# Attention scores issued as head pairs on the two 64-row halves of the PE array, with a shared key tile, new PSUM bank counts and a paired stream schedule

A Trainium2 kernel in raw Bass, reviewed for correctness before it was run.

## The reference

~~~python
import numpy as np
import jax
import jax.numpy as jnp
def _softmax(x, axis=-1):
    return jax.nn.softmax(x, axis=axis)
def _gelu(x):
    return jax.nn.gelu(x, approximate=True)
def _silu(x):
    return jax.nn.silu(x)
def _sigmoid(x):
    return jax.nn.sigmoid(x)
def _layernorm(x, axis=-1, eps=1e-05):
    m = jnp.mean(x, axis=axis, keepdims=True)
    v = jnp.var(x, axis=axis, keepdims=True)
    return (x - m) / jnp.sqrt(v + eps)
def _scatter_add(tgt, idx, src, axis=0):
    return tgt.at[idx].add(src)
def _segment_sum(src, seg, n):
    return jax.ops.segment_sum(src, seg, n)
kernel_name = 'mk_recurrent_d1_jaxref_r8_442af5'
def setup_inputs(seed: int=0):
    np.random.seed(seed)
    _w = jnp.asarray
    def _L0_attn_setup():
        import jax, jax.numpy as jnp
        import numpy as np
        B, T, D = (1, 256, 512)
        H, G = (32, 8)
        HD = D // H
        REP = H // G
        KV_DIM = 2 * HD * G
        key = jax.random.key(seed)
        k0, k1, k2, k3 = jax.random.split(key, 4)
        x = jax.random.normal(k0, (B, T, D), dtype=jnp.float32)
        Wq = jax.random.normal(k1, (D, D), dtype=jnp.float32) * 0.02
        Wkv = jax.random.normal(k2, (D, KV_DIM), dtype=jnp.float32) * 0.02
        Wo = jax.random.normal(k3, (D, D), dtype=jnp.float32) * 0.02
        bo = jnp.zeros((D,), dtype=jnp.float32)
        return {'x': x, 'Wq': Wq, 'Wkv': Wkv, 'Wo': Wo, 'bo': bo}
    _L0_attn_in = _L0_attn_setup()
    def _L0_ffn_setup():
        import jax, jax.numpy as jnp
        import numpy as np
        D_MODEL = 512
        D_HIDDEN = 1376
        RANK = 16
        BATCH, SEQ = (2, 256)
        def _matmul_lora(x, w, a, b, scale=1.0):
            out = jnp.einsum('bsd,hd->bsh', x, w)
            out = out + jnp.einsum('bsr,hr->bsh', jnp.einsum('bsd,rd->bsr', x, a), b) * scale
            return out
        key = jax.random.key(seed)
        ks = jax.random.split(key, 10)
        s = 0.02
        return {'x': jax.random.normal(ks[0], (BATCH, SEQ, D_MODEL), jnp.float32), 'gate_w': jax.random.normal(ks[1], (D_HIDDEN, D_MODEL), jnp.float32) * s, 'up_w': jax.random.normal(ks[2], (D_HIDDEN, D_MODEL), jnp.float32) * s, 'down_w': jax.random.normal(ks[3], (D_MODEL, D_HIDDEN), jnp.float32) * s, 'gate_a': jax.random.normal(ks[4], (RANK, D_MODEL), jnp.float32) * s, 'gate_b': jax.random.normal(ks[5], (D_HIDDEN, RANK), jnp.float32) * s, 'up_a': jax.random.normal(ks[6], (RANK, D_MODEL), jnp.float32) * s, 'up_b': jax.random.normal(ks[7], (D_HIDDEN, RANK), jnp.float32) * s, 'down_a': jax.random.normal(ks[8], (RANK, D_HIDDEN), jnp.float32) * s, 'down_b': jax.random.normal(ks[9], (D_MODEL, RANK), jnp.float32) * s}
    _L0_ffn_in = _L0_ffn_setup()
    _d = {'L0_attn_x': _L0_attn_in['x'], 'L0_attn_Wq': _L0_attn_in['Wq'], 'L0_attn_Wkv': _L0_attn_in['Wkv'], 'L0_attn_Wo': _L0_attn_in['Wo'], 'L0_attn_bo': _L0_attn_in['bo'], 'L0_ffn_gate_w': _L0_ffn_in['gate_w'], 'L0_ffn_up_w': _L0_ffn_in['up_w'], 'L0_ffn_down_w': _L0_ffn_in['down_w'], 'L0_ffn_gate_a': _L0_ffn_in['gate_a'], 'L0_ffn_gate_b': _L0_ffn_in['gate_b'], 'L0_ffn_up_a': _L0_ffn_in['up_a'], 'L0_ffn_up_b': _L0_ffn_in['up_b'], 'L0_ffn_down_a': _L0_ffn_in['down_a'], 'L0_ffn_down_b': _L0_ffn_in['down_b']}
    _x0 = _d['L0_attn_x']
    _d['L0_attn_x'] = jax.random.normal(jax.random.fold_in(jax.random.key(seed), 1), (2, 1024, 512), dtype=_x0.dtype)
    del _x0
    return _d
def reference(L0_attn_x, L0_attn_Wq, L0_attn_Wkv, L0_attn_Wo, L0_attn_bo, L0_ffn_gate_w, L0_ffn_up_w, L0_ffn_down_w, L0_ffn_gate_a, L0_ffn_gate_b, L0_ffn_up_a, L0_ffn_up_b, L0_ffn_down_a, L0_ffn_down_b):
    def _L0_attn_ref(x, Wq, Wkv, Wo, bo):
        import jax, jax.numpy as jnp
        import numpy as np
        B, T, D = (1, 256, 512)
        H, G = (32, 8)
        HD = D // H
        REP = H // G
        KV_DIM = 2 * HD * G
        b, t, d = x.shape
        q = jnp.dot(x, Wq).reshape(b, t, H, HD).transpose(0, 2, 1, 3)
        kv = jnp.dot(x, Wkv).reshape(b, t, G, 2, HD).transpose(2, 3, 0, 1, 4)
        k, v = (kv[:, 0], kv[:, 1])
        k = jnp.broadcast_to(k[:, :, None], (G, b, REP, t, HD)).reshape(b, H, t, HD)
        v = jnp.broadcast_to(v[:, :, None], (G, b, REP, t, HD)).reshape(b, H, t, HD)
        scores = jnp.einsum('bhqd,bhkd->bhqk', q, k)
        causal = jnp.triu(jnp.ones((t, t), dtype=bool), 1)
        scores = jnp.where(causal[None, None], -jnp.inf, scores)
        weights = jax.nn.softmax(scores * (1.0 / HD ** 0.5), axis=-1)
        ctx = jnp.einsum('bhqk,bhkd->bhqd', weights, v)
        ctx = ctx.transpose(0, 2, 1, 3).reshape(b, t, d)
        return jnp.dot(ctx, Wo) + bo
    def _L0_ffn_ref(x, gate_w, up_w, down_w, gate_a, gate_b, up_a, up_b, down_a, down_b):
        import jax, jax.numpy as jnp
        import numpy as np
        D_MODEL = 512
        D_HIDDEN = 1376
        RANK = 16
        BATCH, SEQ = (2, 256)
        def _matmul_lora(x, w, a, b, scale=1.0):
            out = jnp.einsum('bsd,hd->bsh', x, w)
            out = out + jnp.einsum('bsr,hr->bsh', jnp.einsum('bsd,rd->bsr', x, a), b) * scale
            return out
        gate = _matmul_lora(x, gate_w, gate_a, gate_b)
        up = _matmul_lora(x, up_w, up_a, up_b)
        hidden = jax.nn.silu(gate) * up
        out = _matmul_lora(hidden, down_w, down_a, down_b)
        return out
    x = L0_attn_x
    xn = _layernorm(x, axis=-1)
    s = _L0_attn_ref(xn, L0_attn_Wq, L0_attn_Wkv, L0_attn_Wo, L0_attn_bo)
    g = _silu(_L0_ffn_ref(xn, L0_ffn_gate_w, L0_ffn_up_w, L0_ffn_down_w, L0_ffn_gate_a, L0_ffn_gate_b, L0_ffn_up_a, L0_ffn_up_b, L0_ffn_down_a, L0_ffn_down_b))
    x = x + s * g
    return x
_drawn_inputs = setup_inputs
def setup_inputs(seed=0):
    import zlib
    import numpy as np
    out = dict(_drawn_inputs(seed))
    spreads = {'L0_attn_bo': (0.0, 0.8)}
    factors = {'L0_attn_Wq': 8.0,
     'L0_attn_Wkv': 8.0,
     'L0_attn_Wo': 8.0,
     'L0_ffn_gate_w': 8.0,
     'L0_ffn_up_w': 8.0,
     'L0_ffn_down_w': 8.0,
     'L0_ffn_gate_a': 8.0,
     'L0_ffn_gate_b': 8.0,
     'L0_ffn_up_a': 8.0,
     'L0_ffn_up_b': 8.0,
     'L0_ffn_down_a': 8.0,
     'L0_ffn_down_b': 8.0}
    for name, (base, spread) in spreads.items():
        noise = np.random.default_rng([zlib.crc32(name.encode()), seed]).standard_normal(out[name].shape)
        drawn = base * np.exp(spread * noise) if base else spread * noise
        out[name] = jnp.asarray(drawn.astype(out[name].dtype))
    for name, factor in factors.items():
        out[name] = (out[name] * factor).astype(out[name].dtype)
    return out
~~~

## The kernel before

This version passed the check below.

Parts that the change does not touch are left out, as marked.

~~~python
from contextlib import ExitStack
import concourse.bass as bass
from concourse import mybir
F32 = mybir.dt.float32
F32R = mybir.dt.float32r
BF16 = mybir.dt.bfloat16
ACT = mybir.ActivationFunctionType
ALU = mybir.AluOpType
AX = mybir.AxisListType
P = 128
C = 512
LOWEST = -3.0e38
DMA = 16
B, T, D, F, R = 2, 1024, 512, 1376, 16
H, G = 32, 8
HD, REP = D // H, H // G
TOK = B * T
KT = D // P
NCH, TT = TOK // C, C // P
NT = TOK // P
NH = -(-F // P)
rows = [min(P, F - P * h) for h in range(NH)]
FULL = F // P
NBLK = H * HD // P + 1
N = B * G
QT = T // P
ROWS = 3 * HD
AUG = ROWS + 2
BT_COLS = [512, 512, F - 1024]
JOBS = [
    [(0, 0, 512, 0)], [(1, 128, 512, 0), (3, 384, 512, 384)], [(2, 256, 512, 0)],
    [(0, 512, 1024, 0)], [(1, 512, 1024, 0)], [(2, 512, 1024, 0)], [(3, 512, 1024, 0)], [(4, 512, 1024, 0)],
    [(5, 640, 1024, 0), (7, 896, 1024, 384)], [(6, 768, 1024, 0)],
]
NJ = len(JOBS)
JOB_COLS = [max(col + q1 - q0 for _, q0, q1, col in job) for job in JOBS]
HALF = [0, 0, 0, 1, 1, 1, 1, 1, 1, 1]
HALF_END = {2: 0, 9: 1}
DIAGONAL = [[col for kt, q0, _, col in job if P * kt == q0] for job in JOBS]
MASKED = [j for j in range(NJ) if DIAGONAL[j]]
SLOTS = NJ * REP
TOGETHER = {0: [0], 2: [1, 2], 4: [3, 4], 6: [5, 6], 8: [7, 8], 9: [9]}
UNITS = [[(qt, 0, P * (qt + 1), 0, True) for qt in range(4)], []]
for _qt in range(4, QT):
    UNITS[1] += [(_qt, 0, 512, 0, False), (_qt, 512, P * (_qt - 3), 1, True)]
UNIT = [(2 * pair + odd, a, spec) for a in range(2) for pair in range(REP // 2) for spec in UNITS[a] for odd in range(2)]
NU = len(UNIT)
NU_A = REP * len(UNITS[0])
STREAM = []
for _g in range(N):
    for _w in range(NU):
        STREAM.append(("unit", NU * _g + _w))
        if _w == NU_A + 1:
            STREAM.append(("turn", 2 * _g))
        if _w == 1 and _g:
            STREAM.append(("turn", 2 * _g - 1))
STREAM.append(("turn", 2 * N - 1))
POSITION = {entry: p for p, entry in enumerate(STREAM)}
LOAD = 1
FIRST_UNIT, UNIT_SLOTS = 6, 39
CONTEXT = 2
COPY_O = [15, 3]
STORE_O = [16, 4]
INVERT = [26, 14]
STORE_INV = [27, 15]
LAST_SLOTS = 16
KEYS_BLOCK = NBLK - 1
BESIDE = [(0, 0), (1, 0), (0, 1)]
AFTER = [(1, 1), (0, 2), (1, 2), (0, 3), (1, 3)] + [(c, blk) for c in (2, 3) for blk in range(NBLK - 1)]
PROJECTED = []
# ... lines 71 to 73 left out
STEPS = dict(turn=1, proj=KT, value=TT, b_turn=1, fold=2, gate=KT, up=KT, down_fold=2, down=NH, out=KT)
def bank_order():
    for k in range(KT):
        yield "turn", 0, k
    for c in range(NCH):
        yield "proj", c, KEYS_BLOCK
        yield "value", c, 0
        if c + 1 < NCH:
            for k in range(KT):
                yield "turn", c + 1, k
            yield ("proj", *BESIDE[c])
    for c, blk in AFTER:
# ... lines 86 to 100 left out
    for t in range(NT):
        yield "down", t, 0
        if 1 <= t <= NT // 2:
            yield "out", t - 1, 0
        elif t >= NT // 2 + 2:
            yield "out", t - 2, 0
    for t in range(NT - 2, NT):
        yield "out", t, 0
KEYS = list(bank_order())
NUMBER = {key: u for u, key in enumerate(KEYS)}
TOTAL = sum(STEPS[kind] for kind, *_ in NUMBER)
LEAD = sum(STEPS[kind] for (kind, *_), u in NUMBER.items() if u <= NUMBER["proj", 1, 0])
EARLY = sum(STEPS[kind] for (kind, *_), u in NUMBER.items() if u <= NUMBER["proj", 0, 2]) - LEAD
TAIL = LAST_SLOTS + STEPS["down"] * (NT // 2 - 1) + STEPS["out"] * NT // 2
MIDDLE = TOTAL - LEAD - EARLY - TAIL
def interleave(attention, background):
    done = 0
    while done < LEAD:
        done += next(background)
    for slot, _ in enumerate(attention):
        if slot < SLOTS:
            due = LEAD - -EARLY * (slot + 1) // SLOTS
        elif slot < SLOTS * (N + 1):
            due = LEAD + EARLY + MIDDLE * (slot + 1 - SLOTS) // (SLOTS * N)
        else:
            due = LEAD + EARLY + MIDDLE + slot + 1 - SLOTS * (N + 1)
        while done < due:
            done += next(background)
    for _ in background:
        pass
def rounds():
    for i in range(-1, N + 1):
        for n in range(SLOTS if i < N else LAST_SLOTS):
            yield i, n
def stream_slots():
    weight = [150 + spec[2] for _, _, spec in UNIT]
    slots = []
    for kind, n in STREAM:
        if kind == "unit":
            g, w = divmod(n, NU)
            slot = SLOTS * g + FIRST_UNIT + UNIT_SLOTS * sum(weight[:w]) // sum(weight)
        slots.append(slot)
    return slots
STREAM_SLOT = stream_slots()
def entries_due(i, n):
    return [p for p, slot in enumerate(STREAM_SLOT) if slot == SLOTS * (i + 1) + n]
def matmul_hi_lo(pe, out, lhs_hi, lhs_lo, rhs_hi, rhs_lo, start, stop):
    pe.matmul(out, lhs_hi, rhs_hi, start=start, stop=False)
    pe.matmul(out, lhs_hi, rhs_lo, start=False, stop=False)
    return pe.matmul(out, lhs_lo, rhs_hi, start=False, stop=stop)
def layer(nc, x, Wq, Wkv, Wo, bo, gate_w, up_w, down_w, gate_a, gate_b, up_a, up_b, down_a, down_b, out):
    scratch = dict(
        q=[B, H, AUG, T], k=[G, B, 3, HD, T], v=[G, B, P, QT, HD], hid=[NH, P, TOK],
        o=[B, 2, G, P, C], r=[B, 2, H, C],
    )
    s = {n: nc.dram_tensor(f"scratch_{n}", shape, F32).ap() for n, shape in scratch.items()}
    with ExitStack() as ctx:
        def sbuf(stack, name, shape, dt=F32):
            return stack.enter_context(nc.sbuf_tensor(name, shape, dt))
        def low_in_place(stack, name, shape):
            with ExitStack() as brief:
                whole = sbuf(brief, name, shape)
            return whole, sbuf(stack, name + "_lo", shape, F32R)
        def sem(name):
            return ctx.enter_context(nc.semaphore(name))
        q = sbuf(ctx, "q", [P, 2, 2, T], F32R)
        k = sbuf(ctx, "k", [P, 2, 2, T], F32R)
        v = sbuf(ctx, "v", [P, 3, QT, 2, HD])
        prob = sbuf(ctx, "prob", [P, 3, REP, C])
        o_sb = sbuf(ctx, "o_sb", [P, 2, C])
        ident = sbuf(ctx, "ident", [P, P])
        mask = sbuf(ctx, "mask", [P, C])
        junk = sbuf(ctx, "junk", [P, 2, C], BF16)
        part = sbuf(ctx, "part_max", [P, REP, QT, 2])
        neg = sbuf(ctx, "neg_max", [P, REP, QT])
        neg_pad = sbuf(ctx, "neg_pad", [P, 2, P])
        neg_parts = neg_pad[:, :, 0:REP * QT].rearrange("p a (h j t) -> p a h j t", h=REP, j=2)
        neg_rows = sbuf(ctx, "neg_rows", [REP * QT, 2, P])
        sums = sbuf(ctx, "sums", [P, 2, C // 32])
        inv = sbuf(ctx, "inv", [P, 2, C // 32])
        ring = sbuf(ctx, "ring", [P, 8, D])
        a_low = sbuf(ctx, "a_low", [R, F])
        b_low = sbuf(ctx, "b_low", [P, 2, NH, R])
        with ExitStack() as first:
            xh = sbuf(first, "x_hi", [P, NCH, KT, C], F32R)
# ... lines 186 to 209 left out
        with ExitStack() as second:
# ... lines 211 to 217 left out
            hin, hl = low_in_place(second, "hid_in", [P, 2, NH, P])
            hh = sbuf(second, "hid_hi", [P, 2, NH, P], F32R)
            cr, cl = low_in_place(second, "ctx", [P, 3, KT, P])
            rr = sbuf(second, "inv_sums", [P, 3, KT, P])
            ch = sbuf(second, "ctx_hi", [P, 3, KT, P], F32R)
            r1 = sbuf(second, "r1", [P, D])
            xt = sbuf(second, "x_again", [P, 3, D])
        def psum(name):
            return ctx.enter_context(nc.psum_tensor(name, [P, C], F32))
        sb_ = [psum(f"s{i}") for i in range(2)]
        st = [psum(f"st{i}") for i in range(3)]
        ob = psum("o")
        bank = [psum(f"bank{i}") for i in range(2)]
        id_made = sem("id_made")
        mask_made = sem("mask_made")
        zero_made = sem("zero_made")
        const = sem("const")
        zero_stored = sem("zero_stored")
        ones_put = sem("ones_put")
        filled = sem("filled")
# ... lines 238 to 304 left out
        q_dram = s["q"].rearrange("b h r t -> (b h) r t")
        k_dram = s["k"].rearrange("g b j e t -> (g b) (j e) t")
        v_dram = s["v"].rearrange("g b p t e -> (g b) p t e")
        low_rank = ((gate_w, gate_a, gate_b), (up_w, up_a, up_b))
        def bank_of(key):
            return bank[NUMBER[key] % 2]
        def wait_filled(engine, key):
            engine.wait_ge(filled, NUMBER[key] + 1)
        def projection(c, blk):
            return PROJECTED.index((c, blk))
        def read_out(kind, a, b):
            return dict(turn=(xT_hi, KT * a + b + 1), proj=(p_lo, (kind == "proj" and projection(a, b)) + 1), value=(v_copied, a + 1),
                        b_turn=(bT_copied, a + 1), fold=(w_lo, 2 * a + b + 1), gate=(gated_done, NCH * a + b + 1),
                        up=(hid_done, NCH * a + b + 1), down_fold=(d_lo, a + 1), down=(y_done, a + 1),
                        out=(r1_done, a + 1))[kind]
        def head_rows(h, n):
            return slice(64 * (h % 2), 64 * (h % 2) + n)
        block = ctx.enter_context(nc.Block())
        @block.gpsimd
        def _(pool):
            pool.memset(prob[:, 0, 0], 0.0).then_inc(zero_made, 1)
            pool.memset(ident[:, :], 0.0).then_inc(id_made, 1)
            pool.wait_ge(id_made, 1)
            pool.affine_select(out=ident[:, :], in_=ident[:, :], compare_op=ALU.not_equal, fill=1.0, base=0,
                               pattern=[[-1, P]], channel_multiplier=1).then_inc(id_made, 1)
            pool.memset(mask[:, :], 0.0).then_inc(mask_made, 1)
            pool.wait_ge(mask_made, 1)
            pool.affine_select(out=mask[:, C - P:C], in_=mask[:, C - P:C], compare_op=ALU.is_ge, fill=LOWEST, base=0,
                               pattern=[[-1, P]], channel_multiplier=1).then_inc(mask_made, 1)
            pool.memset(o_sb[0:2, :, :], 1.0).then_inc(const, 1)
            pool.memset(k[:, :, :, :].bitcast(F32), 0.0).then_inc(const, 1)
            pool.memset(q[:, :, :, :].bitcast(F32), 0.0).then_inc(const, 1)
            pool.memset(v[:, :, :, :, :], 1.0).then_inc(const, 1)
            pool.memset(part[:, :, :, :], LOWEST).then_inc(const, 1)
            pool.memset(neg_pad[:, :, :], 0.0).then_inc(const, 1)
            def attention():
                for i, n in rounds():
                    j, h = divmod(n, REP)
                    if 0 <= i < N and h == REP - 1 and DIAGONAL[j]:
                        job = NJ * i + j
                        pool.wait_ge(exp_done, REP * (job + 1))
                        for col in DIAGONAL[j]:
                            blk = prob[:, job % 3, :, col:col + P]
                            ins = pool.affine_select(out=blk, in_=blk, compare_op=ALU.is_ge, fill=0.0, base=0,
                                                     pattern=[[0, REP], [1, P]], channel_multiplier=-1)
                        ins.then_inc(masked, 1)
                    yield
            def background():
                yield TOTAL - (STEPS["out"] + STEPS["down"]) * NT
                def add(t):
                    pool.wait_ge(c_landed[t % 3], 9 * DMA * (t // 3 + 1))
                    pool.wait_ge(r2_done, t + 1)
                    pool.tensor_tensor(ring[:, t % 8], ring[:, t % 8], xt[:, t % 3], ALU.add).then_inc(r3_done, 1)
                for t in range(NT):
                    yield STEPS["down"]
                    if 1 <= t <= NT // 2:
                        yield STEPS["out"]
                        add(t - 1)
                    elif t >= NT // 2 + 2:
                        yield STEPS["out"]
                        add(t - 2)
# ... lines 366 to 370 left out
        def _(sp):
            def load_x(c):
                if c >= 2:
                    wait_filled(sp, ("turn", c - 2, KT - 1))
                sp.dma_start(x_in[:, c % 2], x_rows[c]).then_inc(x_landed[c % 2], DMA)
            def store_projection(c, blk):
# ... lines 377 to 395 left out
            def load_raw(n):
                if n == 0:
                    wait_filled(sp, ("turn", NCH - 1, KT - 1))
                if 8 <= n < 2 * NH + 8:
                    wait_filled(sp, ("fold", *divmod(n - 8, 2)))
# ... lines 401 to 451 left out
            def background():
# ... lines 453 to 498 left out
                for t in range(NT):
# ... lines 500 to 506 left out
                    if 1 <= t <= NT // 2:
                        yield STEPS["out"]
                        store_out(t - 1)
                    elif t >= NT // 2 + 2:
                        yield STEPS["out"]
                        store_out(t - 2)
# ... lines 513 to 515 left out
            def attention():
                for i, n in rounds():
                    if n == LOAD and i + 1 < N:
# ... lines 519 to 521 left out
                            (2 * (g // G), blk), (2 * (g // G) + 1, blk), (2 * (g % 2) + 1, KEYS_BLOCK)))
                        for a in range(2):
                            sp.wait_ge(p_stored[a], 3 * DMA * len(range(a, newest + 1, 2)))
                        sp.wait_ge(v_stored, DMA * (2 * (g % 2) + 2))
                        if g < 2:
                            sp.wait_ge(zero_stored, DMA * B)
                        else:
                            sp.wait_ge(st_done, SLOTS * (g - 1))
                        for h in range(2):
                            sp.dma_start(k[head_rows(h, ROWS), g % 2, h].bitcast(F32), k_dram[g])\
                                .then_inc(loaded[g % 2][0], DMA)
                        for h in range(REP):
                            sp.dma_start(q[head_rows(h, AUG), g % 2, h // 2].bitcast(F32), q_dram[REP * g + h])\
                                .then_inc(loaded[g % 2][h // 2], DMA)
                        if g >= 3:
                            sp.wait_ge(pv_done, NJ * (g - 2))
                        sp.dma_start(v[:, g % 3, :, 0], v_dram[g]).then_inc(v_loaded[g % 3], DMA)
                    for p in entries_due(i, n):
                        kind, m = STREAM[p]
                        if kind == "turn":
                            g, a = divmod(m, 2)
                            sp.wait_ge(m_copied, m + 1)
                            for h in range(REP):
                                r0 = 64 * (h % 2) + ROWS
                                sp.dma_start(q[r0:r0 + 2, g % 2, h // 2, C * a:C * (a + 1)].bitcast(F32)
                                             .rearrange("r (a n) -> r a n", n=P),
                                             neg_rows[QT * h:QT * (h + 1), a, :]).then_inc(m_landed[a], DMA)
                    for a in range(2):
                        g = i - a
                        if 0 <= g < N:
                            if n == STORE_O[a]:
                                sp.wait_ge(o_copied, 2 * g + a + 1)
                                sp.dma_start(s["o"][g // G, a, g % G], o_sb[:, a]).then_inc(o_stored[a], DMA)
                                for h in range(REP):
                                    r0 = 32 * h + HD
                                    sp.dma_start(sums[32 * h:32 * h + 32, a],
                                                 o_sb[r0:r0 + 1, a].rearrange("o (s n) -> o s n", s=32))\
                                        .then_inc(sums_landed[a], DMA)
                            if n == STORE_INV[a]:
                                sp.wait_ge(inv_done, 2 * g + a + 1)
                                sp.dma_start(s["r"][g // G, a, REP * (g % G):REP * (g % G + 1)]
                                             .rearrange("h (s n) -> (h s) n", s=32), inv[:, a])\
                                    .then_inc(r_stored[a], DMA)
# ... lines 565 to 570 left out
            sp.dma_start(wq[:, :, :], Wq.rearrange("(k p) n -> p k n", p=P)).then_inc(wq_landed, DMA)
            sp.wait_ge(zero_made, 1)
            for b in range(B):
                sp.dma_start(s["q"][b, :, ROWS:, :].rearrange("h r (a n) -> h (r a) n", n=C), prob[:, 0, 0])\
                    .then_inc(zero_stored, DMA)
            sp.wait_ge(const, 4)
            for a in range(2):
                for h in range(2):
                    r0 = 64 * h + ROWS
                    sp.dma_start(k[r0:r0 + 2, a, h].bitcast(F32).rearrange("r (a n) -> r a n", a=2), o_sb[0:2, :, :])\
                        .then_inc(ones_put, DMA)
            for i, (_, a_, b_) in enumerate(low_rank):
                sp.dma_start(a_gu[:, i], a_).then_inc(low_landed, DMA)
                sp.dma_start(b_low[:, i, 0:FULL], b_[0:FULL * P].rearrange("(h p) r -> p h r", p=P))\
                    .then_inc(low_landed, DMA)
                sp.dma_start(b_low[0:rows[-1], i, FULL], b_[FULL * P:F]).then_inc(low_landed, DMA)
            interleave(attention(), background())
            for i in range(8):
                sp.wait_ge(out_stored[i], DMA * NT // 8)
        @block.tensor
        def _(pe):
            def take_bank(key):
                u = NUMBER[key]
                if u >= 2:
                    pe.wait_ge(*read_out(*KEYS[u - 2]))
                return bank[u % 2]
            def turn_x(c, kt):
                pe.wait_ge(xn_ready, c + 1)
                out_ = take_bank(("turn", c, kt))
                for t in range(TT):
                    mm = pe.transpose(out_[:, t * P:(t + 1) * P], x_in[:, c % 2, t, kt * P:(kt + 1) * P], ident[:, :])
                mm.then_inc(filled, 1)
                yield STEPS["turn"]
            def project(c, blk):
                pe.wait_ge(xT_lo, KT * (c + 1))
                if blk < KEYS_BLOCK:
                    pe.wait_ge(wq_lo, 1)
                else:
                    pe.wait_ge(wk_lo, 1)
                out_ = take_bank(("proj", c, blk))
                for kt in range(KT):
                    if blk < KEYS_BLOCK:
                        lh, ll = (w[:, kt, blk * P:(blk + 1) * P] for w in (wqh, wql))
                    else:
                        lh, ll = (w[:, kt].rearrange("p g e -> p (g e)") for w in (wkh, wkl))
                    mm = matmul_hi_lo(pe, out_[:, :], lh, ll, xh[:, c, kt], xl[:, c, kt], kt == 0, kt == KT - 1)
                    if kt == KT - 1:
                        mm.then_inc(filled, 1)
                    yield 1
            def value(c):
                out_ = take_bank(("value", c, 0))
                for t in range(TT):
# ... lines 623 to 625 left out
                    if t == TT - 1:
                        mm.then_inc(filled, 1)
                    yield 1
            def turn_b(n):
# ... lines 630 to 638 left out
                else:
                    pe.wait_ge(low_d_landed, 2 * DMA)
                    for kt in range(KT):
                        mm = pe.transpose(out_[0:R, kt * P:(kt + 1) * P], b_low[:, 0, kt], ident[:, :])
                mm.then_inc(filled, 1)
                yield STEPS["b_turn"]
            def fold(h, i):
# ... lines 646 to 654 left out
                for kt in range(KT):
                    mm = pe.matmul(out_[:, kt * P:kt * P + hp], a_gu[:, i, kt * P:(kt + 1) * P],
                                   bT[:, i, h * P:h * P + hp], start=False, stop=kt == KT - 1, skip_group_check=True)
                mm.then_inc(filled, 1)
                yield 1
            def hidden(h, c, i):
# ... lines 661 to 665 left out
                for kt in range(KT):
                    mm = matmul_hi_lo(pe, out_[0:hp, :], wh[:, h % 2, i, kt, 0:hp], wl[:, h % 2, i, kt, 0:hp],
                                      xh[:, c, kt], xl[:, c, kt], kt == 0, kt == KT - 1)
                    if kt == KT - 1:
                        mm.then_inc(filled, 1)
                    yield 1
            def fold_down(h):
# ... lines 673 to 682 left out
                pe.matmul(out_[0:hp, :], a_low[:, h * P:h * P + hp], bT_d[:, :], start=False, stop=True,
                          skip_group_check=True).then_inc(filled, 1)
                yield 1
            def down(t):
# ... lines 687 to 689 left out
                for h in range(NH):
# ... lines 691 to 693 left out
                    if h == NH - 1:
                        mm.then_inc(filled, 1)
                    yield 1
            def output(t):
# ... lines 698 to 700 left out
                for kb in range(KT):
                    mm = matmul_hi_lo(pe, out_[:, :], ch[:, t % 3, kb], cl[:, t % 3, kb], woh[:, kb], wol[:, kb],
                                      kb == 0, kb == KT - 1)
                    if kb == KT - 1:
                        mm.then_inc(filled, 1)
                    yield 1
            def background():
# ... lines 708 to 723 left out
                for h in range(NH):
                    for c in range(NCH):
                        for i in range(2):
                            yield from hidden(h, c, i)
                        if c == 1 and h + 1 < NH:
                            for i in range(2):
                                yield from fold(h + 1, i)
                yield from turn_b(6)
                for h in range(NH):
                    yield from fold_down(h)
                for t in range(NT):
                    yield from down(t)
                    if 1 <= t <= NT // 2:
                        yield from output(t - 1)
                    elif t >= NT // 2 + 2:
                        yield from output(t - 2)
                for t in range(NT - 2, NT):
                    yield from output(t)
            def take_score_bank(p):
                if p >= 2:
                    kind, n = STREAM[p - 2]
                    pe.wait_ge(s_read if kind == "unit" else m_copied, n + 1)
                return sb_[p % 2]
            def scores(n):
                g, w = divmod(n, NU)
                h, a, (qt, k0, wd, _, _) = UNIT[w]
                if a == 0 and w % (NU_A // 2) == 0:
                    pe.wait_ge(loaded[g % 2][h // 2], (2 if h else 4) * DMA * (g // 2 + 1))
                if n == 0:
                    pe.wait_ge(ones_put, 4 * DMA)
                out_ = take_score_bank(POSITION["unit", n])
                pe.matmul(out_[:, 0:wd], q[:, g % 2, h // 2, qt * P:(qt + 1) * P],
                          k[:, g % 2, h % 2, k0:k0 + wd], start=True, stop=True).then_inc(s_done, 1)
            def turn_max(n):
                pe.wait_ge(m_split, n + 1)
                out_ = take_score_bank(POSITION["turn", n])
                pe.transpose(out_[:, 0:P], neg_pad[:, n % 2], ident[:, :]).then_inc(m_turned, 1)
            def scores_t(i, n):
                j, h = divmod(n, REP)
                at = SLOTS * i + n
                if h == 0 and (j == 0 or HALF[j] > HALF[j - 1]):
                    pe.wait_ge(m_landed[HALF[j]], REP * DMA * (i + 1))
                if at >= 3:
                    pe.wait_ge(exp_done, at - 2)
                for kt, q0, q1, col in JOBS[j]:
                    mm = pe.matmul(st[at % 3][:, col:col + q1 - q0], k[:, i % 2, h % 2, kt * P:(kt + 1) * P],
                                   q[:, i % 2, h // 2, q0:q1], start=True, stop=True)
                mm.then_inc(st_done, 1)
            def context(job):
                i, j = divmod(job, NJ)
                if DIAGONAL[j]:
                    pe.wait_ge(masked, len(MASKED) * i + MASKED.index(j) + 1)
                else:
                    pe.wait_ge(exp_done, REP * (job + 1))
                if j == 0:
                    pe.wait_ge(v_loaded[i % 3], DMA * (i // 3 + 1))
                if JOBS[j][0][0] == 0 and job > 0:
                    pe.wait_ge(o_copied, 2 * i + HALF[j])
                for kt, q0, q1, col in JOBS[j]:
                    for h in range(REP):
                        mm = pe.matmul(ob[32 * h:32 * h + 2 * HD, q0 % C:q0 % C + q1 - q0],
                                       v[:, i % 3, kt].rearrange("p a e -> p (a e)"),
                                       prob[:, job % 3, h, col:col + q1 - q0],
                                       start=kt == 0, stop=j in HALF_END)
                mm.then_inc(pv_done, 1)
            def pass_stream(p):
                kind, n = STREAM[p]
                if kind == "unit":
                    scores(n)
                else:
                    turn_max(n)
            def attention():
                for i, n in rounds():
                    due = entries_due(i, n)
                    for p in due[0:1]:
                        pass_stream(p)
                    if 0 <= i < N:
                        scores_t(i, n)
                    for p in due[1:]:
                        pass_stream(p)
                    j, h = divmod(n, REP)
                    last = NJ * i + j - 1
                    if h == CONTEXT and 0 <= last < NJ * N:
                        for back in TOGETHER.get(last % NJ, []):
                            context(last - last % NJ + back)
                    yield
            interleave(attention(), background())
        @block.scalar
        def _(act):
# ... lines 813 to 815 left out
            def copy_x(c, kt):
                key = ("turn", c, kt)
                wait_filled(act, key)
                nc.scalar.activation(xT[:, kt], bank_of(key)[:, :], ACT.Copy)
# ... lines 820 to 835 left out
            def copy_b(n):
                key = ("b_turn", n, 0)
                wait_filled(act, key)
                if n < 6:
                    i, piece = divmod(n, 3)
                    dst, wd = bT[:, i, 512 * piece:512 * piece + BT_COLS[piece]], BT_COLS[piece]
                else:
                    dst, wd = bT_d[:, :], D
                nc.scalar.activation(dst, bank_of(key)[0:R, 0:wd], ACT.Copy).then_inc(bT_copied, 1)
            def split_weight(h, i):
                key = ("fold", h, i)
# ... lines 847 to 890 left out
            def background():
# ... lines 892 to 922 left out
                for h in range(NH):
                    for c in range(NCH):
                        yield STEPS["gate"]
                        tanh(h, c)
                        yield STEPS["up"]
                        if c == 1 and h + 1 < NH:
                            for i in range(2):
                                yield STEPS["fold"]
# ... lines 931 to 940 left out
                for t in range(NT):
# ... lines 942 to 945 left out
                    if t < NT // 2:
                        split_context(t)
                    elif t > NT // 2:
                        split_context(t - 1)
                    if 1 <= t <= NT // 2 or t >= NT // 2 + 2:
                        yield STEPS["out"]
                split_context(NT - 1)
                for t in range(NT - 2, NT):
                    yield STEPS["out"]
            def exponential(i, n):
                j, h = divmod(n, REP)
                job, at = NJ * i + j, SLOTS * i + n
                act.wait_ge(st_done, at + 1)
                if h == 0 and job >= 3:
                    act.wait_ge(pv_done, job - 2)
                nc.scalar.activation(prob[:, job % 3, h, 0:JOB_COLS[j]], st[at % 3][:, 0:JOB_COLS[j]], ACT.Exp,
                                     scale=float(HD) ** -0.5).then_inc(exp_done, 1)
            def copy_max(n):
                g, a = divmod(n, 2)
                act.wait_ge(m_turned, n + 1)
                if g:
                    act.wait_ge(m_landed[a], REP * DMA * g)
                nc.scalar.activation(neg_rows[:, a], sb_[POSITION["turn", n] % 2][0:REP * QT, 0:P],
                                     ACT.Copy).then_inc(m_copied, 1)
            def copy_context(g, a):
                act.wait_ge(pv_done, NJ * g + (NJ if a else 3))
                if g:
                    act.wait_ge(o_stored[a], DMA * g)
                    act.wait_ge(sums_landed[a], REP * DMA * g)
                else:
                    act.wait_ge(ones_put, 4 * DMA)
                nc.scalar.activation(o_sb[:, a], ob[:, :], ACT.Copy).then_inc(o_copied, 1)
            def attention():
                for i, n in rounds():
                    if 0 <= i < N:
                        exponential(i, n)
                    for p in entries_due(i, n):
                        kind, m = STREAM[p]
                        if kind == "turn":
                            copy_max(m)
                    for a in range(2):
                        if n == COPY_O[a] and 0 <= i - a < N:
                            copy_context(i - a, a)
                    yield
            interleave(attention(), background())
        @block.vector
        def _(dve):
# ... lines 993 to 1089 left out
            def background():
# ... lines 1091 to 1119 left out
                for h in range(NH):
                    for c in range(NCH):
# ... lines 1122 to 1124 left out
                        up(h, c)
                        if c == 1 and h + 1 < NH:
                            for i in range(2):
                                yield STEPS["fold"]
# ... lines 1129 to 1137 left out
                for t in range(NT):
# ... lines 1139 to 1142 left out
                    if t != NT // 2:
                        n = t if t < NT // 2 else t - 1
                        normalise(n)
                        low_context(n)
                    if 1 <= t <= NT // 2:
                        yield STEPS["out"]
                        combine(t - 1)
                    elif t >= NT // 2 + 2:
                        yield STEPS["out"]
                        combine(t - 2)
                normalise(NT - 1)
                low_context(NT - 1)
                for t in range(NT - 2, NT):
                    yield STEPS["out"]
                    combine(t)
            def maximum(n):
                if n == 0:
                    dve.wait_ge(const, 6)
                    dve.wait_ge(mask_made, 2)
                h, _, (qt, _, wd, dst, diagonal) = UNIT[n % NU]
                bank_ = sb_[POSITION["unit", n] % 2]
                dve.wait_ge(s_done, n + 1)
                if diagonal:
                    ins = dve.tensor_tensor_reduce(junk[:, n % 2, 0:wd], bank_[:, 0:wd], mask[:, C - wd:C], 1.0, LOWEST,
                                                   ALU.add, ALU.max, part[:, h, qt, dst:dst + 1])
                else:
                    ins = dve.tensor_reduce(part[:, h, qt, dst:dst + 1], bank_[:, 0:wd], AX.X, ALU.max)
                ins.then_inc(s_read, 1)
            def split_max(g, a):
                n = 2 * g + a
                tiles = slice(4 * a, 4 * a + 4)
                dve.wait_ge(s_read, NU * g + (NU if a else NU_A))
                dve.tensor_reduce(neg[:, :, tiles], part[:, :, tiles, :], AX.X, ALU.max, negate=True).then_inc(m_step, 1)
                dve.wait_ge(m_step, 2 * n + 1)
                if n >= 2:
                    dve.wait_ge(m_turned, n - 1)
                dve.tensor_copy(neg_parts[:, a, :, 0].bitcast(F32R), neg[:, :, tiles]).then_inc(m_step, 1)
                dve.wait_ge(m_step, 2 * n + 2)
                dve.tensor_tensor(neg_parts[:, a, :, 1].bitcast(F32R), neg[:, :, tiles], neg_parts[:, a, :, 0],
                                  ALU.subtract).then_inc(m_split, 1)
            def invert(g, a):
                dve.wait_ge(sums_landed[a], REP * DMA * (g + 1))
                if g:
                    dve.wait_ge(r_stored[a], DMA * g)
                dve.reciprocal(inv[:, a], sums[:, a]).then_inc(inv_done, 1)
            def attention():
                for i, n in rounds():
                    for p in entries_due(i, n):
                        kind, m = STREAM[p]
                        if kind == "unit":
                            maximum(m)
                            if m % NU in (NU_A - 1, NU - 1):
                                split_max(m // NU, m % NU // (NU - 1))
                    for a in range(2):
                        if n == INVERT[a] and 0 <= i - a < N:
                            invert(i - a, a)
                    yield
            interleave(attention(), background())
_INS = ['x', 'Wq', 'Wkv', 'Wo', 'bo']
_INS = [f"L0_attn_{n}" for n in _INS] + [f"L0_ffn_{n}" for n in (
    'gate_w', 'up_w', 'down_w', 'gate_a', 'gate_b', 'up_a', 'up_b', 'down_a', 'down_b')]
def kernel(**inputs):
# ... lines 1205 to 1209 left out
    for name in _INS:
        a = np.ascontiguousarray(inputs[name])
        arrays[f"in_{name}"] = a
        args.append(nc.dram_tensor(f"in_{name}", a.shape, mybir.dt.from_np(a.dtype), kind="ExternalInput").ap())
    shape = inputs["L0_attn_x"].shape
    args.append(nc.dram_tensor("out", shape, F32, kind="ExternalOutput").ap())
# ... lines 1216 to 1219 left out
~~~

## The change

Each score matmul used to contract over all 128 partitions, with zeros in the half that belonged to the other head. The new version contracts only over the 64 partitions of its own head. It issues the even and odd heads back to back, so that the two halves of the PE array can work side by side.
The zero-padded second copy of the keys goes away, which makes `k` `[P, 2, T]`. One PSUM bank moves from the transposed scores to the row-maximum scores (`S_BANKS, ST_BANKS = 3, 2`). The stream schedule places both units of a pair in one slot, preferring even slots, and the transposed scores are issued for two heads in every even slot.

~~~diff
--- before.py
+++ after.py
@@ -25,8 +25,9 @@
 N = B * G
 QT = T // P
 ROWS = 3 * HD
 AUG = ROWS + 2
+HALF_ROWS = P // 2
 BT_COLS = [512, 512, F - 1024]
 JOBS = [
     [(0, 0, 512, 0)], [(1, 128, 512, 0), (3, 384, 512, 384)], [(2, 256, 512, 0)],
     [(0, 512, 1024, 0)], [(1, 512, 1024, 0)], [(2, 512, 1024, 0)], [(3, 512, 1024, 0)], [(4, 512, 1024, 0)],
@@ -45,8 +46,9 @@
     UNITS[1] += [(_qt, 0, 512, 0, False), (_qt, 512, P * (_qt - 3), 1, True)]
 UNIT = [(2 * pair + odd, a, spec) for a in range(2) for pair in range(REP // 2) for spec in UNITS[a] for odd in range(2)]
 NU = len(UNIT)
 NU_A = REP * len(UNITS[0])
+S_BANKS, ST_BANKS = 3, 2
 STREAM = []
 for _g in range(N):
     for _w in range(NU):
         STREAM.append(("unit", NU * _g + _w))
@@ -133,13 +135,15 @@
         for n in range(SLOTS if i < N else LAST_SLOTS):
             yield i, n
 def stream_slots():
     weight = [150 + spec[2] for _, _, spec in UNIT]
-    slots = []
+    slots, slot = [], -1
     for kind, n in STREAM:
-        if kind == "unit":
+        if kind == "unit" and n % 2 == 0:
             g, w = divmod(n, NU)
-            slot = SLOTS * g + FIRST_UNIT + UNIT_SLOTS * sum(weight[:w]) // sum(weight)
+            even = SLOTS * g + FIRST_UNIT + UNIT_SLOTS * sum(weight[:w]) // sum(weight)
+            even -= even % 2
+            slot = even if even > slot else even + 1
         slots.append(slot)
     return slots
 STREAM_SLOT = stream_slots()
 def entries_due(i, n):
@@ -163,9 +167,9 @@
             return whole, sbuf(stack, name + "_lo", shape, F32R)
         def sem(name):
             return ctx.enter_context(nc.semaphore(name))
         q = sbuf(ctx, "q", [P, 2, 2, T], F32R)
-        k = sbuf(ctx, "k", [P, 2, 2, T], F32R)
+        k = sbuf(ctx, "k", [P, 2, T], F32R)
         v = sbuf(ctx, "v", [P, 3, QT, 2, HD])
         prob = sbuf(ctx, "prob", [P, 3, REP, C])
         o_sb = sbuf(ctx, "o_sb", [P, 2, C])
         ident = sbuf(ctx, "ident", [P, P])
@@ -223,10 +227,10 @@
             r1 = sbuf(second, "r1", [P, D])
             xt = sbuf(second, "x_again", [P, 3, D])
         def psum(name):
             return ctx.enter_context(nc.psum_tensor(name, [P, C], F32))
-        sb_ = [psum(f"s{i}") for i in range(2)]
-        st = [psum(f"st{i}") for i in range(3)]
+        sb_ = [psum(f"s{i}") for i in range(S_BANKS)]
+        st = [psum(f"st{i}") for i in range(ST_BANKS)]
         ob = psum("o")
         bank = [psum(f"bank{i}") for i in range(2)]
         id_made = sem("id_made")
         mask_made = sem("mask_made")
@@ -331,9 +335,9 @@
             pool.wait_ge(mask_made, 1)
             pool.affine_select(out=mask[:, C - P:C], in_=mask[:, C - P:C], compare_op=ALU.is_ge, fill=LOWEST, base=0,
                                pattern=[[-1, P]], channel_multiplier=1).then_inc(mask_made, 1)
             pool.memset(o_sb[0:2, :, :], 1.0).then_inc(const, 1)
-            pool.memset(k[:, :, :, :].bitcast(F32), 0.0).then_inc(const, 1)
+            pool.memset(k[:, :, :].bitcast(F32), 0.0).then_inc(const, 1)
             pool.memset(q[:, :, :, :].bitcast(F32), 0.0).then_inc(const, 1)
             pool.memset(v[:, :, :, :, :], 1.0).then_inc(const, 1)
             pool.memset(part[:, :, :, :], LOWEST).then_inc(const, 1)
             pool.memset(neg_pad[:, :, :], 0.0).then_inc(const, 1)
@@ -527,9 +531,9 @@
                             sp.wait_ge(zero_stored, DMA * B)
                         else:
                             sp.wait_ge(st_done, SLOTS * (g - 1))
                         for h in range(2):
-                            sp.dma_start(k[head_rows(h, ROWS), g % 2, h].bitcast(F32), k_dram[g])\
+                            sp.dma_start(k[head_rows(h, ROWS), g % 2].bitcast(F32), k_dram[g])\
                                 .then_inc(loaded[g % 2][0], DMA)
                         for h in range(REP):
                             sp.dma_start(q[head_rows(h, AUG), g % 2, h // 2].bitcast(F32), q_dram[REP * g + h])\
                                 .then_inc(loaded[g % 2][h // 2], DMA)
@@ -576,9 +580,9 @@
             sp.wait_ge(const, 4)
             for a in range(2):
                 for h in range(2):
                     r0 = 64 * h + ROWS
-                    sp.dma_start(k[r0:r0 + 2, a, h].bitcast(F32).rearrange("r (a n) -> r a n", a=2), o_sb[0:2, :, :])\
+                    sp.dma_start(k[r0:r0 + 2, a].bitcast(F32).rearrange("r (a n) -> r a n", a=2), o_sb[0:2, :, :])\
                         .then_inc(ones_put, DMA)
             for i, (_, a_, b_) in enumerate(low_rank):
                 sp.dma_start(a_gu[:, i], a_).then_inc(low_landed, DMA)
                 sp.dma_start(b_low[:, i, 0:FULL], b_[0:FULL * P].rearrange("(h p) r -> p h r", p=P))\
@@ -738,38 +742,45 @@
                     elif t >= NT // 2 + 2:
                         yield from output(t - 2)
                 for t in range(NT - 2, NT):
                     yield from output(t)
-            def take_score_bank(p):
-                if p >= 2:
-                    kind, n = STREAM[p - 2]
+            def wait_score_bank(p):
+                if p >= S_BANKS:
+                    kind, n = STREAM[p - S_BANKS]
                     pe.wait_ge(s_read if kind == "unit" else m_copied, n + 1)
-                return sb_[p % 2]
-            def scores(n):
+            def score_pair(n):
                 g, w = divmod(n, NU)
                 h, a, (qt, k0, wd, _, _) = UNIT[w]
                 if a == 0 and w % (NU_A // 2) == 0:
                     pe.wait_ge(loaded[g % 2][h // 2], (2 if h else 4) * DMA * (g // 2 + 1))
                 if n == 0:
                     pe.wait_ge(ones_put, 4 * DMA)
-                out_ = take_score_bank(POSITION["unit", n])
-                pe.matmul(out_[:, 0:wd], q[:, g % 2, h // 2, qt * P:(qt + 1) * P],
-                          k[:, g % 2, h % 2, k0:k0 + wd], start=True, stop=True).then_inc(s_done, 1)
+                p = POSITION["unit", n]
+                for odd in range(2):
+                    wait_score_bank(p + odd)
+                for odd in range(2):
+                    half = head_rows(odd, HALF_ROWS)
+                    pe.matmul(sb_[(p + odd) % S_BANKS][:, 0:wd], q[half, g % 2, h // 2, qt * P:(qt + 1) * P],
+                              k[half, g % 2, k0:k0 + wd], start=True, stop=True).then_inc(s_done, 1)
             def turn_max(n):
+                p = POSITION["turn", n]
                 pe.wait_ge(m_split, n + 1)
-                out_ = take_score_bank(POSITION["turn", n])
-                pe.transpose(out_[:, 0:P], neg_pad[:, n % 2], ident[:, :]).then_inc(m_turned, 1)
+                wait_score_bank(p)
+                pe.transpose(sb_[p % S_BANKS][:, 0:P], neg_pad[:, n % 2], ident[:, :]).then_inc(m_turned, 1)
             def scores_t(i, n):
                 j, h = divmod(n, REP)
                 at = SLOTS * i + n
                 if h == 0 and (j == 0 or HALF[j] > HALF[j - 1]):
                     pe.wait_ge(m_landed[HALF[j]], REP * DMA * (i + 1))
-                if at >= 3:
-                    pe.wait_ge(exp_done, at - 2)
+                if at >= ST_BANKS:
+                    pe.wait_ge(exp_done, at)
                 for kt, q0, q1, col in JOBS[j]:
-                    mm = pe.matmul(st[at % 3][:, col:col + q1 - q0], k[:, i % 2, h % 2, kt * P:(kt + 1) * P],
-                                   q[:, i % 2, h // 2, q0:q1], start=True, stop=True)
-                mm.then_inc(st_done, 1)
+                    for odd in range(2):
+                        half = head_rows(odd, HALF_ROWS)
+                        mm = pe.matmul(st[odd][:, col:col + q1 - q0], k[half, i % 2, kt * P:(kt + 1) * P],
+                                       q[half, i % 2, h // 2, q0:q1], start=True, stop=True)
+                        if kt == JOBS[j][-1][0]:
+                            mm.then_inc(st_done, 1)
             def context(job):
                 i, j = divmod(job, NJ)
                 if DIAGONAL[j]:
                     pe.wait_ge(masked, len(MASKED) * i + MASKED.index(j) + 1)
@@ -785,23 +796,18 @@
                                        v[:, i % 3, kt].rearrange("p a e -> p (a e)"),
                                        prob[:, job % 3, h, col:col + q1 - q0],
                                        start=kt == 0, stop=j in HALF_END)
                 mm.then_inc(pv_done, 1)
-            def pass_stream(p):
-                kind, n = STREAM[p]
-                if kind == "unit":
-                    scores(n)
-                else:
-                    turn_max(n)
             def attention():
                 for i, n in rounds():
-                    due = entries_due(i, n)
-                    for p in due[0:1]:
-                        pass_stream(p)
-                    if 0 <= i < N:
+                    if 0 <= i < N and n % 2 == 0:
                         scores_t(i, n)
-                    for p in due[1:]:
-                        pass_stream(p)
+                    for p in entries_due(i, n):
+                        kind, m = STREAM[p]
+                        if kind == "turn":
+                            turn_max(m)
+                        elif m % 2 == 0:
+                            score_pair(m)
                     j, h = divmod(n, REP)
                     last = NJ * i + j - 1
                     if h == CONTEXT and 0 <= last < NJ * N:
                         for back in TOGETHER.get(last % NJ, []):
@@ -957,16 +963,16 @@
                 job, at = NJ * i + j, SLOTS * i + n
                 act.wait_ge(st_done, at + 1)
                 if h == 0 and job >= 3:
                     act.wait_ge(pv_done, job - 2)
-                nc.scalar.activation(prob[:, job % 3, h, 0:JOB_COLS[j]], st[at % 3][:, 0:JOB_COLS[j]], ACT.Exp,
+                nc.scalar.activation(prob[:, job % 3, h, 0:JOB_COLS[j]], st[at % ST_BANKS][:, 0:JOB_COLS[j]], ACT.Exp,
                                      scale=float(HD) ** -0.5).then_inc(exp_done, 1)
             def copy_max(n):
                 g, a = divmod(n, 2)
                 act.wait_ge(m_turned, n + 1)
                 if g:
                     act.wait_ge(m_landed[a], REP * DMA * g)
-                nc.scalar.activation(neg_rows[:, a], sb_[POSITION["turn", n] % 2][0:REP * QT, 0:P],
+                nc.scalar.activation(neg_rows[:, a], sb_[POSITION["turn", n] % S_BANKS][0:REP * QT, 0:P],
                                      ACT.Copy).then_inc(m_copied, 1)
             def copy_context(g, a):
                 act.wait_ge(pv_done, NJ * g + (NJ if a else 3))
                 if g:
@@ -1159,9 +1165,9 @@
                 if n == 0:
                     dve.wait_ge(const, 6)
                     dve.wait_ge(mask_made, 2)
                 h, _, (qt, _, wd, dst, diagonal) = UNIT[n % NU]
-                bank_ = sb_[POSITION["unit", n] % 2]
+                bank_ = sb_[POSITION["unit", n] % S_BANKS]
                 dve.wait_ge(s_done, n + 1)
                 if diagonal:
                     ins = dve.tensor_tensor_reduce(junk[:, n % 2, 0:wd], bank_[:, 0:wd], mask[:, C - wd:C], 1.0, LOWEST,
                                                    ALU.add, ALU.max, part[:, h, qt, dst:dst + 1])
~~~

## The check

The check is the build for the chip, then a run in the instruction-level simulator with its race detector on. The run must end, and the outputs must be finite and agree with the reference within bounds. The ways it can end:

A. it passes
B. a data race: two accesses to the same memory (SBUF, PSUM or DRAM) that nothing orders, a PSUM bank conflict among them
C. a semaphore race: a wait that different increments can meet, or an increment or clear that is not ordered with a wait and can change what the wait sees
D. deadlock or hang: instructions wait on each other for ever, whether the build finds the cycle, the simulator stops, or the run times out
E. NaN or inf turns up in an output or on the way
F. wrong values: finite, but they differ from the reference by more than the check allows
G. a read of memory that was never written or still holds another tile's data, or an access out of bounds
H. the build refuses the kernel: no space, an operand or instruction that the hardware rules do not allow, or a check of the builder such as low-precision accumulation
I. the chip stops the program with an error

## The review, before the run

**Transposed-score banks `st`.** PE writes and ACT reads them. `scores_t` runs only for even `n`, and `SLOTS` is 40, so `at` is even and `st[odd]` is the bank ACT reads as `st[at % ST_BANKS]`.
- Both banks are rewritten, so exponentials `at-2` and `at-1` must be finished. `pe.wait_ge(exp_done, at)` says exactly that.
- `st_done` rises under `if kt == JOBS[j][-1][0]`. The two-part jobs have distinct kt (1 and 3, 5 and 7), so each head increments once: two per even slot, 40 per round. ACT's `at + 1` and SP's `SLOTS * (g - 1)` still hold.

**Score banks `sb_`.** Turns are appended after w=1, w=17 and the last unit, all odd, so a pair always holds adjacent positions p and p+1 and two different banks of three.
- The waits name `STREAM[p-3]` and `STREAM[p-2]`, both outside the pair and already issued.
- The turn after unit 17 waits for unit 15. The pair 18/19 waits for 16 and 17. Unit 20 waits for the turn through `m_copied`.
- DVE and ACT use `% S_BANKS` too. PSUM totals 3+2+1+2 = 8 banks.

**Row tiles.** The Trainium skill's PSUM page says two row tiles writing one bank at once collide. In `scores_t`, rows 0–63 always write `st[0]` and rows 64–127 always write `st[1]`. In `score_pair`, neighbouring matmuls use different banks, and a bank returns only after its reader has signalled. The TensorE page has matmuls completing in program order, so the counts on `s_done` keep their meaning.

**Schedule.** Pair weights sum to 25632. Within a group the pairs land at 6, 7, 8, 9, 10, 12, 13, 14, 16, 18, 20, 22, 23, 24, 26, 28, 30, 32, 34, 36, 37, 38, 40, 42. The next group starts at 46, so slots rise strictly and none is lost.
- Turn `2g` falls at round g-1, n=16, and is needed at round g, n=0.
- Turn `2g+1` falls at round g, n=6 (n=2 for the last group), and is needed at n=12.

**Deadlock.** Every wait points to an earlier slot, or to the same slot in a consistent order. `scores_t` at slot s needs exponentials before s. Exponential s+1 uses what PE issued at s. In the last turn's slot, PE issues units 46/47, DVE reads them and splits the maximum, PE turns it, and ACT copies it. Contexts 1 and 2 run at n=14, before the `pv_done` waits of jobs 4 and 5. `exp_done` introduces no cycle.

**Key tile.** Rows 0–47 and 64–111 are loaded. Rows 48–49 and 112–113 are ones. The rest is zero from the `memset`.
- The pieces are disjoint. SP waits for `const` 4, and PE waits for `ones_put` and `loaded`.
- `loaded` still gets four DMAs on index 0 and two on index 1. The waits at w=0 and w=8 are on even units, so `score_pair` meets them.
- The reload of buffer g%2 follows all transposed scores of round g-2.

**Query tile.** Rows 50–63 and 114–127 are zero. The maximum's DMA writes one 512-column half, and the units still running read the other half.

**Numerics.** The omitted rows contributed zero products. Hi/lo parts and augmented rows stay in the same half in both operands. Every score matmul has `start=True, stop=True`, so no partial sum depends on written bits.

**Least trust.** The float32r operands with 64 rows starting at partition 64 deserve it. The PSUM page says float32r forces the full column group; here the output has all 128 columns from partition 0, and only the rows are tiled. Start 64 with size 64 is a regular row tile, and `context` already relies on placement derived from the output's start partition. No visible line proves that the builder accepts float32r there.

Chances: A 83%, B 4%, C 2%, D 3%, E 1%, F 2%, G 1%, H 3%, I 1%.

Forecast: A.

## The result

The version failed with a data race.

~~~text
RaceCondition: Single-core race (core 0)
WRITE(junk) without proper synchronization with prior op WRITE(junk) which is DVE instruction #94, but this WRITE is only synchronized with DVE instructions through #93.
Prior Instruction I-10374 : DVE TENSOR_TENSOR_REDUCE_ADD_MAX wait:S[s_done]>=2 out=[dt.bfloat16@junk_set+512:[[1024, 128], [1, 128]], dt.float32@part_max_set+16:[[64, 128], [1, 1]]] in=[dt.float32@s1_set:[[512, 128], [1, 128]], dt.float32@mask_set+384:[[512, 128], [1, 128]], -300000000000000000000000000000000000000, 1] isa_opcode=174 verify=True op_name=TENSOR_TENSOR_REDUCE_ADD_MAX rd1_en=True subdim=0 shape=CustomDveShape.TTSS imm2=0.0 row=1 perf_max=0 stateful=False 
Current Instruction I-10378 : DVE TENSOR_TENSOR_REDUCE_ADD_MAX wait:S[s_done]>=4 out=[dt.bfloat16@junk_set+512:[[1024, 128], [1, 256]], dt.float32@part_max_set+18:[[64, 128], [1, 1]]] in=[dt.float32@s0_set:[[512, 128], [1, 256]], dt.float32@mask_set+256:[[512, 128], [1, 256]], -300000000000000000000000000000000000000, 1] isa_opcode=174 verify=True op_name=TENSOR_TENSOR_REDUCE_ADD_MAX rd1_en=True subdim=0 shape=CustomDveShape.TTSS imm2=0.0 row=1 perf_max=0 stateful=False 
~~~

## The repair

A later version passed the same check. Against the failing version:

~~~diff
--- before.py
+++ after.py
@@ -168,19 +168,19 @@
         def sem(name):
             return ctx.enter_context(nc.semaphore(name))
         q = sbuf(ctx, "q", [P, 2, 2, T], F32R)
         k = sbuf(ctx, "k", [P, 2, T], F32R)
         v = sbuf(ctx, "v", [P, 3, QT, 2, HD])
         prob = sbuf(ctx, "prob", [P, 3, REP, C])
         o_sb = sbuf(ctx, "o_sb", [P, 2, C])
         ident = sbuf(ctx, "ident", [P, P])
         mask = sbuf(ctx, "mask", [P, C])
-        junk = sbuf(ctx, "junk", [P, 2, C], BF16)
+        junk = sbuf(ctx, "junk", [P, S_BANKS, C], BF16)
         part = sbuf(ctx, "part_max", [P, REP, QT, 2])
         neg = sbuf(ctx, "neg_max", [P, REP, QT])
         neg_pad = sbuf(ctx, "neg_pad", [P, 2, P])
         neg_parts = neg_pad[:, :, 0:REP * QT].rearrange("p a (h j t) -> p a h j t", h=REP, j=2)
         neg_rows = sbuf(ctx, "neg_rows", [REP * QT, 2, P])
         sums = sbuf(ctx, "sums", [P, 2, C // 32])
         inv = sbuf(ctx, "inv", [P, 2, C // 32])
         ring = sbuf(ctx, "ring", [P, 8, D])
         a_low = sbuf(ctx, "a_low", [R, F])
@@ -1163,19 +1163,19 @@
                     combine(t)
             def maximum(n):
                 if n == 0:
                     dve.wait_ge(const, 6)
                     dve.wait_ge(mask_made, 2)
                 h, _, (qt, _, wd, dst, diagonal) = UNIT[n % NU]
                 bank_ = sb_[POSITION["unit", n] % S_BANKS]
                 dve.wait_ge(s_done, n + 1)
                 if diagonal:
-                    ins = dve.tensor_tensor_reduce(junk[:, n % 2, 0:wd], bank_[:, 0:wd], mask[:, C - wd:C], 1.0, LOWEST,
+                    ins = dve.tensor_tensor_reduce(junk[:, n % S_BANKS, 0:wd], bank_[:, 0:wd], mask[:, C - wd:C], 1.0, LOWEST,
                                                    ALU.add, ALU.max, part[:, h, qt, dst:dst + 1])
                 else:
                     ins = dve.tensor_reduce(part[:, h, qt, dst:dst + 1], bank_[:, 0:wd], AX.X, ALU.max)
                 ins.then_inc(s_read, 1)
             def split_max(g, a):
                 n = 2 * g + a
                 tiles = slice(4 * a, 4 * a + 4)
                 dve.wait_ge(s_read, NU * g + (NU if a else NU_A))
                 dve.tensor_reduce(neg[:, :, tiles], part[:, :, tiles, :], AX.X, ALU.max, negate=True).then_inc(m_step, 1)
~~~

## Which parts matter

Each of these was run through the same check:

- only the part of the repair at lines 177 to 177 (from `junk = sbuf(ctx, "junk", [P, 2, C], BF16)`) of the failing version: failed with a data race, as before
- only the part of the repair at lines 1172 to 1172 (from `ins = dve.tensor_tensor_reduce(junk[:, n % 2, 0:wd], bank_[:, 0:wd], m`) of the failing version: was refused by the build ("IndexError: index 2 for dimension 1 is out of range [0, 2) for [128, 2, 512]. Note bass does not support negative indexing. /   line 1206, in _: interleave(attention(), background()) /   line 122, in interleave: for slot, _ in enumerate(attention):")

## Why

**The fault.** `junk` is the discarded elementwise output of the masked maximum on DVE. It has two slots, `junk = sbuf(ctx, "junk", [P, 2, C], BF16)`, and unit n writes `junk[:, n % 2, 0:wd]`. Only masked units write it. The first 16 units of a group are all masked, so there unit n overwrites what unit n-2 wrote. Nothing in `maximum` waits for that earlier DVE instruction; its wait per unit is `dve.wait_ge(s_done, n + 1)`.

**How the old version ordered it.** The order came through PE. With two score banks, the matmul of unit n waited for the reader of stream entry p-2. Where that entry is a unit, this means `s_read >= n-1`, so unit n-2 had finished on DVE. `s_done >= n+1` carried that fact back to DVE. The two `junk` slots were safe because the score banks were also two.

**What the change did.** `wait_score_bank` now looks back `S_BANKS = 3` entries. Away from turns, a pair starting at even n waits for units n-3 and n-2 before either matmul.
- The even unit needs n-2 and gets it.
- The odd unit n+1 needs n-1, and neither bank wait covers n-1.

**The tool's numbers.** In group 0 no turn comes before unit 18, so units 0 to 3 stand at positions 0 to 3.
- The prior instruction waits `S[s_done]>=2`, so it is unit 1: head 1, width 128, bank `s1`, `junk` offset 512.
- The current one waits `S[s_done]>=4`, so it is unit 3: head 1, width 256, bank `s0`, the same offset.
- For the pair 2/3, position 2 has no wait and position 3 waits for `STREAM[0]`, that is `s_read >= 1`.
- So unit 3 knows only that unit 0 is finished. Units 0 and 1 share a schedule slot, so they are neighbours on DVE. That fits "only synchronized with DVE instructions through #93", with unit 1 as #94.
- Unit 2 reuses slot 0 after unit 0. The same wait for `STREAM[0]` covers it, which is why the first report is unit 3.

**The repair.** Two lines work together: `junk` gets `S_BANKS` slots, and its index becomes `n % S_BANKS`. Unit n now overwrites unit n-3.
- Without a turn nearby, the even unit's n-3 and the odd unit's (n+1)-3 = n-2 are exactly what the pair waited for.
- Around a turn, units 18 and 19 wait for units 16 and 17, while their earlier writers are 15 and 13. Units 20 and 21 wait for the turn and unit 18; they are not masked and do not write `junk`.

This is a cure and not a silencing: every reuse is now ordered by waits that already exist.

Both lines are needed, as the runs show. The larger buffer alone still indexes by `n % 2` and failed with the data race as before. The index alone was refused by the build: "index 2 for dimension 1 is out of range [0, 2)". The repair contains nothing else.

Keeping two slots and adding `dve.wait_ge(s_read, n - 1)` in `maximum` for n >= 2 should also order the writes; not run.

**Not settled.** Some vector code is left out, so other uses of `junk` cannot be excluded. The failing run reports one race only. The later pass, with only these two lines changed, shows that the row tiles, bank counts and schedule satisfy the check.

## On a chip

Probably only the checker objects: in the code shown `junk` is never read, and the maxima that matter go to separate elements of `part`. The Trainium skill's VectorE page says that back-to-back Vector operations need a wait for a read after a write, and that an instruction that is not held may start early. It reports no measurement of two overlapping writes, so the order of the bytes in `junk` on silicon is not shown.

## The review in hindsight

The review missed the fault and gave B 4%. The gap is in its section on score banks: "DVE and ACT use `% S_BANKS` too." That is true of the PSUM banks, but the review did not ask what else had relied on the old lag of two.

The line that relied on it is printed as context in the diff, just below the changed one: `junk[:, n % 2, 0:wd]`, beside `bank_ = sb_[POSITION["unit", n] % S_BANKS]`. The review never lists `junk`, although it goes through `st`, `sb_`, `k` and `q` one by one.

It already had the needed arithmetic. It wrote that "The waits name `STREAM[p-3]` and `STREAM[p-2]`", which means that, away from turns, these waits do not order the odd unit of a pair after the odd unit before it. Applied to a buffer with two slots, that gives units 1 and 3 directly.

The place it trusted least, float32r operands with 64 rows at partition 64, was not the fault: the repaired version keeps them and passes.

## What to carry to other kernels

When a change alters a bank count or the distance of a reuse wait, list every buffer rotated by the same counter, scratch outputs that nobody reads included. A buffer with no wait of its own may be ordered only through another resource's wait, so check that its slot count fits the new distance, or give it a wait of its own. Here the race detector wanted an ordering chain even between two overlapping writes by DVE, so work out for each slot which earlier instruction the wait really covers. Do it for each member when work is issued in pairs.
